# A change to a kernel

A Trainium2 kernel in raw Bass. Each change is traced through the code before it is run; then its result is given, and at the end why.

## The inputs

From the reference program:

~~~python
kernel_name = 'mk_sandwich_d1_jaxref_r4_343e3b'
_drawn_inputs = setup_inputs
def setup_inputs(seed: int=0):
    np.random.seed(seed)
    _w = jnp.asarray
    def _L0_attn_setup():
        import jax, jax.numpy as jnp
        import numpy as np
        H = 16
        G = 4
        THETA = 10000.0
        def _rope(x, cos, sin):
            x0 = x[..., ::2]
            x1 = x[..., 1::2]
            r0 = x0 * cos - x1 * sin
            r1 = x0 * sin + x1 * cos
            return jnp.stack([r0, r1], axis=-1).reshape(x.shape)
        key = jax.random.key(seed)
        ks = jax.random.split(key, 5)
        B, S, D = (2, 512, 256)
        return {'x': jax.random.normal(ks[0], (B, S, D), jnp.float32), 'Wq': jax.random.normal(ks[1], (D, D), jnp.float32) * 0.02, 'Wk': jax.random.normal(ks[2], (D, D // G), jnp.float32) * 0.02, 'Wv': jax.random.normal(ks[3], (D, D // G), jnp.float32) * 0.02, 'Wo': jax.random.normal(ks[4], (D, D), jnp.float32) * 0.02}
    _L0_attn_in = _L0_attn_setup()
    def _L0_ffn_setup():
        import jax, jax.numpy as jnp
        import numpy as np
        THRESH_FACTOR = 0.7
        def ternary_quantize(w):
            delta = THRESH_FACTOR * jnp.mean(jnp.abs(w))
            return jnp.where(w > delta, 1.0, jnp.where(w < -delta, -1.0, 0.0)).astype(w.dtype)
        key = jax.random.key(seed)
        k1, k2, k3 = jax.random.split(key, 3)
        B, S, D_IN, D_OUT = (8, 1024, 256, 256)
        inp = {'input': jax.random.normal(k1, (B, S, D_IN), dtype=jnp.float32), 'weight': jax.random.normal(k2, (D_OUT, D_IN), dtype=jnp.float32) * (1.0 / np.sqrt(D_IN)), 'alpha': jnp.ones((1,), dtype=jnp.float32), 'bias': jax.random.normal(k3, (D_OUT,), dtype=jnp.float32) * (1.0 / np.sqrt(D_IN))}
        return inp
    _L0_ffn_in = _L0_ffn_setup()
    _d = {'L0_attn_x': _L0_attn_in['x'], 'L0_attn_Wq': _L0_attn_in['Wq'], 'L0_attn_Wk': _L0_attn_in['Wk'], 'L0_attn_Wv': _L0_attn_in['Wv'], 'L0_attn_Wo': _L0_attn_in['Wo'], 'L0_ffn_weight': _L0_ffn_in['weight'], 'L0_ffn_alpha': _L0_ffn_in['alpha'], 'L0_ffn_bias': _L0_ffn_in['bias']}
    _x0 = _d['L0_attn_x']
    _d['L0_attn_x'] = jax.random.normal(jax.random.fold_in(jax.random.key(seed), 1), (8, 1024, 256), dtype=_x0.dtype)
    del _x0
    return _d
def setup_inputs(seed=0):
    import zlib
    import numpy as np
    out = dict(_drawn_inputs(seed))
    spreads = {}
    factors = {'L0_attn_Wq': 3.738, 'L0_attn_Wk': 3.697, 'L0_ffn_bias': 8.0}
    for name, (base, spread) in spreads.items():
        noise = np.random.default_rng([zlib.crc32(name.encode()), seed]).standard_normal(out[name].shape)
        drawn = base * np.exp(spread * noise) if base else spread * noise
        out[name] = jnp.asarray(drawn.astype(out[name].dtype))
    for name, factor in factors.items():
        out[name] = (out[name] * factor).astype(out[name].dtype)
    return out
~~~

## The kernel

This version passes the check below. Parts that the changes do not touch are left out, as marked.

~~~python
import concourse.bass as bass
from concourse import mybir
from contextlib import ExitStack
F32 = mybir.dt.float32
F16 = mybir.dt.float16
I32 = mybir.dt.int32
ALU = mybir.AluOpType
ACT = mybir.ActivationFunctionType
AX = mybir.AxisListType
P = 128
B, S, D = 8, 1024, 256
H, HKV = 16, 4
G = H // HKV
HD = D // H
NPAIR = HD // 2
HALF = S // 2
KT = S // P
ST = HALF // P
DT = D // P
# ... lines 20 to 28 left out
MROWS = 2
# ... lines 30 to 38 left out
LAG = 2
STEPS = HKV * KT
# ... lines 41 to 45 left out
VCOLS = 2 * HD
# ... lines 47 to 56 left out
EPI = {8: [("WO", 0, 1)], 9: [("WO", 1, 1)], 10: [("WO", 2, 1)], 11: [("WO", 3, 1)],
       20: [("HT", 0)], 22: [("HT", 1)], 25: [("FF", 0, 2)], 27: [("FF", 2, 2)]}
EPI_ALONE = {8: [("WO", 0, 1)], 9: [("WO", 1, 1)], 10: [("WO", 2, 1)], 11: [("WO", 3, 1)],
# ... lines 60 to 62 left out
A_MOM, Y_MOM, F_MOM = (9, 10, 11, 11), (15, 15, 16, 16), (27, 27, 30, 30)
INVERT, SPREAD, SCALED = {22: 0, 4: -1}, {22: 0, 4: -1}, {27: 0, 7: -1}
X_NORM_FIRST, X_NORM, A_NORM, Y_NORM, F_NORM = 8, 18, 12, 17, 31
ACT_SPLIT, BIAS = {21: 0, 23: 1}, {26: (0, 1), 28: (2, 3)}
# ... lines 67 to 91 left out
class Half:
    def __init__(self, b, qc, scores=True, maxima=STEPS, turned=range(1, HKV + 1), pro=None, pro1=None,
                 epi=None, late=None, rot=None, base=0, first=0, steps=STEPS, load_x=None, mom=None, flush=True):
        self.b, self.qc = b, qc
        self.scores = scores
        self.maxima = maxima
        self.turned = turned
        self.pro = pro
        self.pro1 = pro1
        self.epi = epi
        self.base = base
        self.first = first
        self.steps = range(first, steps)
# ... lines 105 to 107 left out
        self.mom = mom
        self.early = pro is not None and mom is not None
        self.x_mom = X_MOM_FIRST if self.early else X_MOM
        self.x_norm = X_NORM_FIRST if self.early else X_NORM
        self.x_load = X_LOAD_FIRST if self.early else X_LOAD
        self.x_split = X_SPLIT_FIRST if self.early else X_SPLIT
# ... lines 114 to 119 stand in the diff
        n = 0
        for s in self.steps:
            for i, j in enumerate(JORDER):
                if scores:
# ... lines 124 to 129 left out
    def turns(self, s):
        return s % KT == TURN and s // KT + 1 in self.turned
    def jobs(self, s):
        out = [("MT", s // KT)] if self.turns(s) else []
        if self.pro is not None:
            out += (PRO_ALONE if self.alone else PRO_EARLY if self.early else PRO).get(s, [])
# ... lines 136 to 142 stand in the diff
    def values_at(self, s):
        kinds = [job[0] for job in self.jobs_behind(s, 1)]
        if kinds and "XT" not in kinds and "HT" not in kinds:
            return {3: ALL}
        return {1: (0, 1), 3: (1, 2)}
    def jobs_behind(self, s, i):
        if i == 1 and self.scores:
            return [job for job in self.jobs(s) if job[0] != "MT"]
        if i == 3:
            return [job for job in self.jobs(s) if job[0] == "MT" or not self.scores]
# ... lines 153 to 157 left out
def sandwich_kernel(nc, x, wq, wk, wv, wo, wf, alpha, bias, rope_q, rope_k, out):
    ctx = ExitStack()
    with ctx:
        def sb(name, shape, dt):
            return ctx.enter_context(nc.sbuf_tensor(name, shape, dt))
        def sem(name):
            return ctx.enter_context(nc.semaphore(name))
# ... lines 165 to 184 left out
        heads = sb("heads", [P, 2, HALF], F32)
        pairs = sb("pairs", [P, DT, HALF], F32)
# ... lines 187 to 190 left out
        attnT = sb("attnT", [P, DT, HALF], F32)
# ... lines 192 to 195 left out
        wq_in = sb("wq_in", [P, DT, D], F32)
# ... lines 197 to 213 left out
        ident = sb("ident", [P, P], F32)
# ... lines 215 to 219 left out
        m_half = sb("m_half", [P, KT], F32)
        def stats(name, n):
            return (sb(f"{name}_bn", [P, n, 6], F32), sb(f"{name}_mv", [P, n, 2], F32),
                    sb(f"{name}_nm", [P, n], F32), sb(f"{name}_ve", [P, n], F32),
                    sb(f"{name}_rs", [P, n], F32), sem(f"{name}_joined"))
        st_x, st_a, st_y, st_f = stats("sx", KT), stats("sa", ST), stats("sy", ST), stats("sf", ST)
# ... lines 226 to 231 stand in the diff
        consts = sem("consts")
        w_cols = sem("w_cols")
        w_high = sem("w_high")
        w_parted = sem("w_parted")
# ... lines 236 to 246 left out
        x_first = [sem(f"x_first{n}") for n in range(KT // XT_TILES)]
        res_loaded = sem("res_loaded")
        ring_full = sem("ring_full")
        ring_read = sem("ring_read")
        max_full = sem("max_full")
        max_read = sem("max_read")
        max_split = sem("max_split")
        max_loaded = sem("max_loaded")
        pv_step = sem("pv_step")
        heads_read = sem("heads_read")
        heads_moved = sem("heads_moved")
# ... lines 258 to 263 stand in the diff
        y_mom = sem("y_mom")
        f_mom = sem("f_mom")
        x_norm = sem("x_norm")
        a_norm = sem("a_norm")
        y_added = sem("y_added")
        y_norm = sem("y_norm")
# ... lines 270 to 283 left out
        divided = sem("divided")
        last_added = sem("last_added")
        stored = sem("stored")
        def schedule(half, eng, prepare=None):
# ... lines 288 to 299 left out
            for b in range(B - 2):
                h = Half(b, 1, pro1=b + 1, epi=(b, 0), late=(b - 1, 1) if b > 0 else None, rot=(b + 1, 0),
                         base=at, mom=b + 2)
                half(h)
                at += h.count
                h = Half(b + 1, 0, pro=b + 2, epi=(b, 1), late=(b, 0), rot=(b + 1, 1),
                         base=at, load_x=b + 3 if b + 3 < B else None)
# ... lines 307 to 319 left out
        def at_least(eng, s, value):
            if not isinstance(value, int) or value > 0:
                eng.wait_ge(s, value)
        def root(eng, st, n, norm):
            eng.tensor_tensor(st[4][:, :], st[3][:, :], m_half[:, 0:n], ALU.pow).then_inc(norm, 1)
        def join(eng, st, n, mom, nth):
            bn, mv, nm, ve, _, joined = st
            at = nth * JOIN_OPS
            eng.wait_ge(mom, (nth + 1) * n)
# ... lines 329 to 332 left out
            eng.tensor_scalar(nm[:, :], mv[:, :, 0], -0.5, None, ALU.mult).then_inc(joined, 1)
            eng.tensor_scalar(ve[:, :], ve[:, :], 1.0 / D, EPS, ALU.mult, ALU.add).then_inc(joined, 1)
            eng.tensor_scalar(mv[:, :, 1], mv[:, :, 1], 0.5, None, ALU.mult).then_inc(joined, 1)
            eng.wait_ge(joined, at + 6)
            eng.tensor_tensor(mv[:, :, 1], mv[:, :, 1], mv[:, :, 1], ALU.mult).then_inc(joined, 1)
# ... lines 338 to 340 left out
        def normalise(eng, dst, src, st, n, norm, nth, per):
            _, _, nm, _, rs, _ = st
            eng.wait_ge(norm, RAISED + nth * per + 1)
# ... lines 344 to 372 left out
        def rotate_q(eng, h, row, a):
# ... lines 374 to 381 left out
            eng.tensor_tensor(rot_mul[:, 3, :], odd, cs[:, 0, :], ALU.mult).then_inc(rot_step, 1)
# ... lines 383 to 404 left out
        def split_x(eng, h, n):
# ... lines 406 to 410 left out
            eng.wait_ge(ring_full, h.base)
# ... lines 412 to 414 left out
        def split_weights(eng):
# ... lines 416 to 421 left out
            for src, dst in ((q, wq_parts), (k, wk_parts)):
                eng.tensor_tensor(dst[:, 1, :, :, :].rearrange("p t e n -> p (t e n)"), src,
                                  dst[:, 0, :, :, :].rearrange("p t e n -> p (t e n)"), ALU.subtract).then_inc(w_parted, 1)
        def norm_attention(eng, nth):
            normalise(eng, act, act, st_a, ST, a_norm, nth, ST + 1)
            eng.wait_ge(res_loaded, (nth + 1) * 16)
            for t in range(ST):
                eng.wait_ge(a_norm, RAISED + nth * (ST + 1) + 2 + t)
                eng.tensor_tensor(res[:, t, :], res[:, t, :], act[:, t, :], ALU.add).then_inc(y_added, 1)
        def split_act(eng, h, nth, dt):
            eng.wait_ge(ring_read, h.done("HT", dt))
            eng.tensor_copy(act_parts[:, 0, dt, :], actT[:, dt, :]).then_inc(act_part, 1)
            eng.wait_ge(act_part, nth * DT + dt + 1)
            eng.tensor_tensor(act_parts[:, 1, dt, :], actT[:, dt, :], act_parts[:, 0, dt, :], ALU.subtract)\
               .then_inc(act_split, 1)
        def add_bias(eng, h, tiles):
            for t in tiles:
                eng.wait_ge(ring_read, h.done("FF", t, 1) if h.alone else h.done("FF", t // 2 * 2, 2))
                eng.tensor_tensor(act[:, t, :], act[:, t, :], bias_sb[:, :], ALU.add).then_inc(biased, 1)
# ... lines 441 to 449 left out
        def scale_heads(eng, h, pair):
            eng.wait_ge(inv_spread, (h.pair0 + pair + 1) * 16)
            if pair < 0:
                eng.wait_ge(ring_full, h.base)
            elif h.epi is not None:
                eng.wait_ge(ring_full, h.done("WO", ST - 1, 1))
            eng.tensor_tensor(attnT[:, pair % DT, :], pairs[:, pair % DT, :], inv_rows[:, pair % DT, :], ALU.mult)\
               .then_inc(divided, 1)
        def roots(eng, h, s):
            if h.mom is not None and s == h.x_norm:
                join(eng, st_x, KT, x_mom, h.mom)
# ... lines 461 to 467 stand in the diff
                            eng.wait_ge(mom, (nth + 2) * ST + 2)
                        else:
# ... lines 470 to 476 stand in the diff
            if h.pro is not None:
                if s in h.x_split:
                    for n in h.x_split[s]:
                        split_x(eng, h, n)
            if h.rot is not None and s == Q_ROT:
                rotate_q(eng, h, *h.rot)
                split_q(eng, *h.rot)
            if h.pro1 is not None and s == 1 - LEAD:
                rotate_q(eng, h, h.pro1, 1)
                split_q(eng, h.pro1, 1)
# ... lines 487 to 500 stand in the diff
            if h.epi is not None:
                if s == F_NORM:
                    norm_forward(eng, h, nth)
        block = ctx.enter_context(nc.Block())
        @block.sync
        def _(eng):
# ... lines 507 to 511 left out
            for dst, src in ((wk_in, wk), (wq_in, wq)):
# ... lines 513 to 547 left out
            def swap_k(h):
                eng.wait_ge(ring_read, h.done("K", 1) if h.alone else h.done("K"))
# ... lines 550 to 565 left out
            def move_heads(h, g):
                eng.wait_ge(heads_read, h.group0 + g + 1)
# ... lines 568 to 571 left out
                eng.dma_start(sums[r:r + P // 2, g // 2 % 2, :], heads[1:P:VCOLS, g % 2, :])\
                   .then_inc(heads_moved, 16)
                eng.dma_start(pairs[r:r + P // 2, g // 2 % 2, :], heads[0:P:2, g % 2, :])\
                   .then_inc(heads_moved, 16)
            def store_inverses(h, pair):
                eng.wait_ge(inverted, h.pair0 + pair + 1)
                eng.dma_start(inv_dram[pair % DT, :, :].rearrange("j (k n) -> (j k) n", n=FOLD),
                              inv_sums[:, pair % DT, :]).then_inc(inv_stored, 16)
            def spread_inverses(h, pair):
                at_least(eng, divided, h.pair0 + pair)
                eng.wait_ge(inv_stored, (h.pair0 + pair + 1) * 16)
                eng.dma_start(inv_rows[:, pair % DT, :],
                              inv_dram[pair % DT, :, :].unsqueeze(1).broadcast_to([2 * G, HD, HALF]))\
                   .then_inc(inv_spread, 16)
            def half(h):
                if h.load_x is not None and h.pro is None:
                    eng.wait_ge(ring_full, h.base)
                    load_x(h.load_x)
                if h.scores or h.flush:
                    eng.wait_ge(ring_full, h.base)
# ... lines 592 to 598 stand in the diff
                        eng.wait_ge(f_norm, RAISED + (lb * 2 + lq + 1) * (ST + 2))
                        eng.dma_start(out[lb, lq * HALF:(lq + 1) * HALF, :].rearrange("(t p) d -> p t d", p=P),
                                      res[:, :, :]).then_inc(stored, 16)
                    if h.epi is not None and s == RES_LOAD:
                        load_res(*h.epi)
# ... lines 604 to 610 stand in the diff
                    if h.rot is not None and s == Q_STAGE:
                        stage_q(*h.rot)
                    if h.rot is not None and s == Q_LOAD:
                        load_q(*h.rot)
                    if h.turns(s):
                        nxt = h.qc * HKV + s // KT + 1
                        qc, g = nxt // HKV % 2, nxt % HKV
                        eng.wait_ge(ring_read, h.done("MT", s // KT))
                        for side in range(2):
# ... lines 620 to 626 stand in the diff
                        take_k(h.b + 1, s // KT - 1)
                    if h.pro is not None and s == K_SWAP:
                        swap_k(h)
                    if h.pro is not None and s == K_STAGE:
                        stage_k(h.pro)
                    if h.epi is not None and s == STEPS - 1 and h.alone:
                        eb, eq = h.epi
# ... lines 634 to 637 left out
                if h.alone and h.pro is not None:
# ... lines 639 to 648 left out
        def _(eng):
            for s in (x_norm, a_norm, y_norm, f_norm):
                eng.sem_inc(s, RAISED)
            eng.memset(ident[:, :], 0.0).then_inc(consts, 1)
            eng.memset(ident_h[:, :], 0.0).then_inc(consts, 1)
            eng.wait_ge(consts, 2)
            for m in (ident, ident_h):
                eng.affine_select(out=m[:, :], in_=m[:, :], compare_op=ALU.not_equal, fill=1.0, base=0,
# ... lines 657 to 661 left out
            eng.wait_ge(consts, CONSTS)
            def take_v(h, b, g):
                eng.tensor_copy(v_cols[:, g, :, :].rearrange("p k (c v) -> p k c v", v=2)[:, :, :, 0], v_next[:, :, g * HD:(g + 1) * HD])\
# ... lines 665 to 670 stand in the diff
                    if h.scores and h.qc == 1 and s in V_TAKEN and h.b is not LAST:
                        eng.wait_ge(ring_read, h.done("V", 3))
                        for g in V_TAKEN[s]:
                            eng.wait_ge(pv_step, (h.group0 + g + 1) * KT)
                            take_v(h, h.b + 1, g)
                    if h.alone and h.pro is not None and s == Q_ROT_FIRST:
# ... lines 677 to 681 left out
                    if h.alone and h.pro is not None and s == h.x_norm:
# ... lines 683 to 690 left out
        def _(eng):
# ... lines 692 to 711 left out
            def move(dst, src, unit=1.0):
                eng.activation(dst, src, ACT.Copy, scale=unit).then_inc(ring_read, 1)
            def columns(part):
                return (part[0] * HALF // 2, (part[0] + 1) * HALF // 2) if part else (0, HALF)
            def half(h):
                n = 0
                for s in h.steps:
                    if h.alone and h.pro is not None and s == 24:
                        stage_first_q()
# ... lines 721 to 726 stand in the diff
                        if i == 2 and (s + LEAD) % KT == 0 and h.first < s <= h.maxima:
                            high_max(h, (s + LEAD) // KT - 1)
                        if h.scores:
                            eng.wait_ge(ring_full, h.done("ST", s, j))
                            eng.activation(probs[:, s % PSLOTS, j, :], ring[:, (h.base + n) % RING, :], ACT.Exp,
# ... lines 732 to 734 left out
            def high_max(h, g):
                nth, par = h.group0 + g, g % 2
                eng.wait_ge(max_read, (nth + 1) * G * ST)
                if h.scores:
                    eng.wait_ge(ring_full, h.done("MT", g - 3) if g >= 3 else h.base)
                rows = row_max[:, par, :].rearrange("p (r n) -> p r n", r=2)
                eng.activation(max_parts[:, par, :, 0, :], rows, ACT.Copy, scale=1.0 / ROW_UNIT).then_inc(max_split, 1)
            def copy_jobs(h, jobs, n):
                for job in jobs:
                    kind, a = job[0], job[1:]
                    src = ring[:, (h.base + n) % RING, :]
                    eng.wait_ge(ring_full, h.done(*job))
# ... lines 747 to 753 left out
                    elif kind == "K":
                        if h.pro > 0:
                            eng.wait_ge(rot_step, rot_at(h.pro - 1, "K") + 2)
# ... lines 757 to 769 left out
                    elif kind == "HT":
                        eng.activation(actT[:, a[0], :], src, ACT.Copy, scale=ACT_UNIT).then_inc(ring_read, 1)
                    elif kind == "WO":
                        eng.wait_ge(f_norm, RAISED + (h.epi[0] * 2 + h.epi[1]) * (ST + 2))
# ... lines 774 to 780 left out
            def read_heads(h, g):
                nth = h.group0 + g
                eng.wait_ge(pv_step, (nth + 1) * KT)
                at_least(eng, heads_moved, (nth - 1) * 32)
                eng.activation(heads[:, g % 2, :], pv[:, :], ACT.Copy).then_inc(heads_read, 1)
            schedule(half, eng, prepare)
        @block.tensor
        def _(eng):
            eng.wait_ge(consts, CONSTS_FIRST)
            def warm(n):
                for _ in range(n):
                    eng.matmul(smax[:, 0, 0, 0:P], ident[:, :], ident[:, :], start=True, stop=True)
# ... lines 793 to 796 left out
            for dt in range(DT):
                mm = eng.matmul(smax[:, 1, 1, 0:HKV * HD], ones[:, :], wf_neg[:, dt, 0:HKV * HD],
                                start=(dt == 0), stop=(dt == DT - 1))
            mm.then_inc(summed, 1)
# ... lines 801 to 804 left out
            def maxima(h, g, part, side, c):
# ... lines 806 to 819 left out
                mm = eng.matmul(smax[:, side, c, :],
                                q_rows[at:to, qc, kv * KVP + jp, qt * P:(qt + 1) * P],
                                k_rows[at:to, kv, c * 512:(c + 1) * 512], start=True, stop=True)
                if c == 1:
                    mm.then_inc(max_full, 1)
            def values(h, s, first, last):
                step = h.group0 * KT + s
                g, kt = s // KT % HKV, s % KT
                if first == 0:
# ... lines 829 to 832 left out
                    if s >= 0:
                        eng.wait_ge(ring_read, h.done("ST", s, G - 1))
                    else:
                        eng.wait_ge(ring_read, h.base)
                cols = slice(first * HALF // 2, last * HALF // 2)
                for j in range(G):
                    mm = eng.matmul(pv[j * VCOLS:(j + 1) * VCOLS, cols], v_cols[:, g, kt, :],
                                    probs[:, s % PSLOTS, j, cols], start=(kt == 0 and first == 0),
                                    stop=(kt == KT - 1), skip_group_check=True)
                if last == 2:
                    mm.then_inc(pv_step, 1)
            def half(h):
                n = 0
                for s in h.steps:
# ... lines 847 to 853 stand in the diff
                            maxima(h, mg, mkt, 1 - i // 2, i % 2)
                        if h.scores:
                            if i == 0 and kt == 0:
                                eng.wait_ge(max_loaded, (h.group0 + g + 1) * 32)
                            at_least(eng, ring_read, h.ring_free(n))
                            at, to = j % 2 * SIDE, j % 2 * SIDE + SROWS
                            eng.matmul(ring[:, (h.base + n) % RING, :],
                                       k_rows[at:to, g, kt * P:(kt + 1) * P],
                                       q_rows[at:to, h.qc, g * KVP + j // 2, :], start=True, stop=True)\
                               .then_inc(ring_full, 1)
                            n += 1
                        if i == 1:
                            n = projections(h, h.jobs_behind(s, i), n)
                        if i in parts:
# ... lines 868 to 873 stand in the diff
                    dst = ring[:, (h.base + n) % RING, :]
                    at_least(eng, ring_read, h.ring_free(n))
                    if kind == "MT":
                        nth = h.group0 + a[0] + 1
                        par = (a[0] + 1) % 2
                        eng.wait_ge(max_split, (nth + 1) * 2)
                        mm = eng.transpose(dst[0:MROWS * G * ST, 0:P // 2].bitcast(F16),
                                           max_parts[:, par, :, :, :].rearrange("p r m n -> p (r m n)"),
                                           ident_h[:, :])
                    elif kind == "XT":
                        eng.wait_ge(x_norm, RAISED + (h.pro + 1) * (KT + 1))
                        for t in range(ST):
                            mm = eng.transpose(dst[:, t * P:(t + 1) * P],
                                               x_in[:, a[1] * ST + t, a[0] * P:(a[0] + 1) * P],
                                               ident[:, :])
                    elif kind == "K":
                        if h.alone:
                            eng.wait_ge(w_cols, 6 * DT)
                        if h.alone and a[0] == 0:
                            eng.wait_ge(abs_done, 1)
                            eng.matmul(smax[:, 0, 1, 0:1], ones[:, :], abs_sum[:, :], start=True, stop=True).then_inc(w_prep, 1)
# ... lines 895 to 898 left out
                        else:
                            eng.wait_ge(w_parted, 2)
                            eng.wait_ge(x_parted, h.pro * len(XT_JOBS))
                            products = [(wk_parts[:, wm, dt, :, :], x_parts[:, xm, dt, :])
                                        for xm, wm in PRODUCTS for dt in range(DT)]
                        first, last = (a[0] * HALF // 2, (a[0] + 1) * HALF // 2) if a else (0, HALF)
                        for k, (w, xs) in enumerate(products):
                            for half_of, eo in ((0, 0), (0, 1), (1, 0), (1, 1)):
                                tile = (half_of * 2 + eo) * NPAIR * HKV
                                mm = eng.matmul(dst[tile:tile + NPAIR * HKV, 0:last - first], w[:, eo, :],
                                                xs[:, half_of * HALF + first:half_of * HALF + last],
                                                start=(k == 0), stop=(k == len(products) - 1),
                                                skip_group_check=True)
                    elif kind == "Q" and h.alone:
                        at = a[0] * HALF + a[2] * HALF // 2
                        for dt in range(DT):
                            mm = eng.matmul(dst[:, 0:HALF // 2],
                                            wq_sb[:, dt, a[1], :, :, :].rearrange("p i r h -> p (i r h)"),
                                            xT[:, dt, at:at + HALF // 2], start=(dt == 0), stop=(dt == DT - 1))
                    elif kind == "Q":
                        eng.wait_ge(w_parted, 2)
                        eng.wait_ge(x_parted, (h.pro1 if a[0] else h.pro) * len(XT_JOBS))
                        at = a[0] * HALF
                        for k, (xm, wm) in enumerate(PRODUCTS):
                            for dt in range(DT):
                                mm = eng.matmul(dst[:, :], wq_parts[:, wm, dt, a[1], :], x_parts[:, xm, dt, at:at + HALF],
                                                start=(k + dt == 0), stop=(k == len(PRODUCTS) - 1 and dt == DT - 1))
                    elif kind == "WT":
                        eng.wait_ge(w_prep, WP_TURNED - 1)
                        for dt in range(DT):
                            for ot in range(DT):
                                mm = eng.transpose(dst[:, dt * D + ot * P:dt * D + (ot + 1) * P],
                                                   wf_tern[:, ot, dt * P:(dt + 1) * P], ident[:, :])
                    elif kind == "V":
                        if h.alone and a[0] == 0:
                            eng.wait_ge(proj_loaded, 3 * 16)
                        for t in range(2):
                            for dt in range(DT):
                                at = (2 * a[0] + t) * P
                                mm = eng.matmul(dst[:, t * HKV * HD:(t + 1) * HKV * HD],
                                                xT[:, dt, at:at + P], wv_sb[:, dt, :],
                                                start=(dt == 0), stop=(dt == DT - 1))
                    elif kind == "HT":
                        eng.wait_ge(y_norm, RAISED + (h.epi[0] * 2 + h.epi[1] + 1) * (ST + 1))
                        for t in range(ST):
# ... lines 944 to 950 stand in the diff
                    elif kind == "FF":
                        eng.wait_ge(act_split, (h.epi[0] * 2 + h.epi[1] + 1) * SPLIT_ACT)
                        for t in range(a[1]):
                            for k in range(2 * DT):
                                m, dt = k // DT, k % DT
                                at = (a[0] + t) * P
                                mm = eng.matmul(dst[:, t * D:(t + 1) * D], act_parts[:, m, dt, at:at + P],
                                                wfT[:, dt, :], start=(k == 0), stop=(k == 2 * DT - 1))
                    mm.then_inc(ring_full, 1)
# ... lines 960 to 963 left out
        def _(eng):
            def part_columns():
                for dt in range(DT):
                    for eo in range(2):
                        for side in range(2):
                            eng.tensor_scalar(wq_sb[:, dt, eo, :, side, :],
                                              wq_in[:, dt, :].rearrange("p (h r i e) -> p r e i h", h=NPH, r=2, e=2)[:, side, eo],
                                              scales[:, 0:1], W_UNIT, ALU.mult, ALU.mult).then_inc(w_cols, 1)
                        eng.tensor_scalar(wk_sb[:, dt, eo, :, :],
                                          wk_in[:, dt, :].rearrange("p (h i e) -> p e i h", h=HKV, e=2)[:, eo],
                                          scales[:, 1:2], W_UNIT, ALU.mult, ALU.mult).then_inc(w_cols, 1)
            def square_weights():
                eng.wait_ge(w_loaded, 2 * 16)
                eng.tensor_tensor(wf_tern[:, :, :], wq_in[:, :, :], wq_in[:, :, :], ALU.mult).then_inc(squared, 1)
                eng.tensor_tensor(wf_neg[:, :, 0:HKV * HD], wk_in[:, :, :], wk_in[:, :, :], ALU.mult)\
                   .then_inc(squared, 1)
            def measure_weights():
                eng.wait_ge(summed, 1)
                eng.tensor_reduce(norms[:, 0:1], smax[:, 1, 0, 0:D], AX.X, ALU.max).then_inc(normed, 1)
                eng.tensor_reduce(norms[:, 1:2], smax[:, 1, 1, 0:HKV * HD], AX.X, ALU.max).then_inc(normed, 1)
                eng.wait_ge(normed, 2)
                eng.tensor_scalar(norms[:, :], norms[:, :], NORM_LEAST, None, ALU.max).then_inc(normed, 2)
            def scale_weights():
                eng.wait_ge(rooted, 1)
                eng.tensor_scalar(units[:, :], units[:, :], ENTRY_MOST, None, ALU.mult).then_inc(scaled, 1)
# ... lines 989 to 993 left out
                eng.tensor_tensor(exp_unit[:, :], scales[:, 0:1], scales[:, 1:2], ALU.mult).then_inc(scaled, 1)
                eng.wait_ge(scaled, 3)
                eng.reciprocal(exp_unit[:, :], exp_unit[:, :]).then_inc(scaled, 1)
                eng.wait_ge(scaled, 4)
                eng.tensor_scalar(exp_unit[:, :], exp_unit[:, :], 1.25, None, ALU.mult).then_inc(scaled, 1)
# ... lines 999 to 1002 left out
                eng.tensor_scalar(exp_unit[:, :], exp_unit[:, :], SCALE, None, ALU.mult).then_inc(scaled, 1)
            def prepare_forward():
# ... lines 1005 to 1011 left out
                eng.tensor_scalar(delta[:, 1:2], delta[:, 0:1], -1.0, None, ALU.mult).then_inc(w_prep, 1)
# ... lines 1013 to 1020 left out
            def join_here(st, n, mom, nth):
                bn, mv, nm, ve = st[:4]
                at = (nth + 1) * n
                eng.wait_ge(mom, at)
                for i in range(n):
                    eng.bn_aggr(mv[:, i, :], bn[:, i, :]).then_inc(mom, 1)
                eng.wait_ge(mom, at + n)
                eng.tensor_scalar(nm[:, :], mv[:, :, 0], -1.0, None, ALU.mult).then_inc(mom, 1)
                eng.tensor_scalar(ve[:, :], mv[:, :, 1], EPS, None, ALU.add).then_inc(mom, 1)
            def due(s, when, first, last):
                at = when.index(s) if s in when else 0
                return range(at + min(first, when.count(s)), at + min(last, when.count(s)))
            def statistics(h, s, first, last):
                if h.mom is not None:
                    for t in due(s, h.x_mom, first, last):
                        if h.mom == 0:
                            eng.wait_ge(x_first[t // XT_TILES], 16)
                        elif t == 0:
                            eng.wait_ge(x_loaded, h.mom * 16)
                            eng.wait_ge(x_norm, RAISED + h.mom * (KT + 1))
                        eng.bn_stats(st_x[0][:, t, :], x_in[:, t, :]).then_inc(x_mom, 1)
# ... lines 1042 to 1062 stand in the diff
                    eng.bn_stats(st_f[0][:, t, :], act[:, t, :]).then_inc(f_mom, 1)
                    if h.alone and t == ST - 1:
                        join_here(st_f, ST, f_mom, nth)
            def reduce_max(h, g, unit):
                eng.wait_ge(max_full, (h.group0 + g) * G * ST + unit + 1)
                side, at = 1 - unit % 2, (1 - unit % 2) * KVP * ST + unit // 2
                eng.tensor_reduce(row_max[:, g % 2, at:at + 1],
                                  smax[:, side, :, :].rearrange("p c n -> p (c n)"),
                                  AX.X, ALU.max).then_inc(max_read, 1)
            def invert(h, pair):
                eng.wait_ge(heads_moved, (h.pair0 + pair + 1) * 2 * 32)
                eng.reciprocal(inv_sums[:, pair % DT, :], sums[:, pair % DT, :]).then_inc(inverted, 1)
            def split_max(h, g):
# ... lines 1076 to 1078 left out
                eng.scalar_tensor_tensor(max_parts[:, par, :, 1, :], rows, 1.0 / ROW_UNIT, max_parts[:, par, :, 0, :],
                                         ALU.mult, ALU.subtract).then_inc(max_split, 1)
            def half(h):
                for s in h.steps:
                    g, part = (s + LEAD) // KT, (s + LEAD) % KT
                    room = h.between_units(s)
                    if s < h.maxima:
                        if part == 0:
                            at_least(eng, max_split, (h.group0 + g - 1) * 2)
                        reduce_max(h, g, 2 * part)
                        statistics(h, s, 0, room)
                        reduce_max(h, g, 2 * part + 1)
                        if part == 0 and s > h.first:
                            split_max(h, g - 1)
                    else:
# ... lines 1094 to 1100 stand in the diff
                    statistics(h, s, room, KT)
                    if h.alone and h.pro is not None:
                        if s == h.x_norm - 1:
                            square_weights()
# ... lines 1105 to 1114 left out
                            eng.wait_ge(rot_first, 3)
                            eng.wait_ge(rot_other, 3)
                            eng.sem_inc(rot_step, ROT_OPS[1])
                            split_q(eng, 0, 0)
# ... lines 1119 to 1125 stand in the diff
CONSTS = 8
CONSTS_FIRST = 6
WP_TURNED = 7
def rope_tables():
# ... lines 1130 to 1154 left out
~~~

## The check

Each version is built for the chip and then run in the instruction-level simulator with its race detector on. The run must end, and the outputs must be finite and agree with the reference within bounds. A version can fail by a data race, a semaphore race, a deadlock, NaN or inf, wrong values, a read of memory that it has not written, or a refusal by the build. The simulator fills memory that was never written with NaN and refuses most reads of bytes that still belong to an earlier tile.

## Change 1, to the kernel above

~~~diff
--- before.py
+++ after.py
@@ -114,6 +114,8 @@
         self.flush = flush
         self.alone = not scores and not maxima
         self.very_first = scores and not flush
+        self.behind = 1 if scores and epi is not None and pro is None and pro1 is None else 0
+        self.last = self.alone and epi is not None
         self.group0 = b * NGROUP + qc * HKV
         self.pair0 = b * (NGROUP // 2) + qc * (HKV // 2)
         self.place = {}
@@ -136,7 +138,7 @@
         if self.pro1 is not None:
             out += (PRO1 if self.scores else PRO1_ALONE if self.alone else {}).get(s, [])
         if self.epi is not None:
-            out += (EPI_ALONE if self.alone else EPI).get(s, [])
+            out += (EPI_ALONE if self.alone else EPI).get(s - self.behind, [])
         return out
     def between_units(self, s):
         return max((ROOM.get(job[0], 0) for job in self.jobs_behind(s, 1)), default=0)
@@ -226,6 +228,11 @@
         ring = ctx.enter_context(nc.psum_tensor("ring", [P, RING, 512], F32))
         smax = ctx.enter_context(nc.psum_tensor("smax", [P, 2, 2, 512], F32))
         pv = ctx.enter_context(nc.psum_tensor("pv", [P, 512], F32))
+        fold_out = smax[:, 0, 1, 0:2 * P]
+        picked = smax[P // 2:P, 1, 0, :]
+        inv_out = smax[:, 1, 1, :]
+        pick_rows = wq_in[:, 0, :].rearrange("p (c j d) -> p c j d", c=ST, j=G)
+        inv_fold = wq_in[:, 1, :]
         w_loaded = sem("w_loaded")
         proj_loaded = sem("proj_loaded")
         late_loaded = sem("late_loaded")
@@ -258,6 +265,13 @@
         inverted = sem("inverted")
         inv_stored = sem("inv_stored")
         inv_spread = sem("inv_spread")
+        sums_folded = sem("sums_folded")
+        sums_inverted = sem("sums_inverted")
+        last_picked = sem("last_picked")
+        last_paired = sem("last_paired")
+        pick_made = sem("pick_made")
+        inverses_out = sem("inverses_out")
+        tile_scaled = sem("tile_scaled")
         v_ready = sem("v_ready")
         x_mom = sem("x_mom")
         a_mom = sem("a_mom")
@@ -461,7 +475,8 @@
                 root(eng, st_x, KT, x_norm)
             if h.epi is not None:
                 nth = h.epi[0] * 2 + h.epi[1]
-                for at, st, mom, norm in ((A_NORM, st_a, a_mom, a_norm), (Y_NORM, st_y, y_mom, y_norm),
+                for at, st, mom, norm in ((A_NORM + h.behind, st_a, a_mom, a_norm),
+                                          (Y_NORM + h.behind, st_y, y_mom, y_norm),
                                           (F_NORM, st_f, f_mom, f_norm)):
                     if s == at:
                         if h.alone:
@@ -470,7 +485,7 @@
                             join(eng, st, ST, mom, nth)
                         root(eng, st, ST, norm)
         def between(eng, h, s):
-            if s in SCALED and (h.scores if SCALED[s] >= 0 else h.flush):
+            if s in SCALED and (h.scores if SCALED[s] >= 0 else h.flush and not h.last):
                 scale_heads(eng, h, SCALED[s])
             if h.mom is not None and s == h.x_norm:
                 normalise(eng, x_in, x_in, st_x, KT, x_norm, h.mom, KT + 1)
@@ -487,14 +502,14 @@
                 split_weights(eng)
             if h.epi is not None:
                 nth = h.epi[0] * 2 + h.epi[1]
-                if s == A_NORM:
+                if s == A_NORM + h.behind:
                     norm_attention(eng, nth)
-                if s == Y_NORM:
+                if s == Y_NORM + h.behind:
                     normalise(eng, act, res, st_y, ST, y_norm, nth, ST + 1)
-                if s in ACT_SPLIT:
-                    split_act(eng, h, nth, ACT_SPLIT[s])
-                if s in BIAS:
-                    add_bias(eng, h, BIAS[s])
+                if s - h.behind in ACT_SPLIT:
+                    split_act(eng, h, nth, ACT_SPLIT[s - h.behind])
+                if s - h.behind in BIAS:
+                    add_bias(eng, h, BIAS[s - h.behind])
             if h.pro is not None and s == K_ROT:
                 rotate_k(eng, h)
                 split_k(eng, h.pro, rot_out[:, 0, :])
@@ -592,7 +607,7 @@
                 if h.scores and h.qc == 0 and h.flush:
                     take_k(h.b, HKV - 1)
                 for s in h.steps:
-                    if s % KT == LAG and ((s > LAG and h.scores) or (s == LAG and h.flush)):
+                    if s % KT == LAG and ((s > LAG and h.scores) or (s == LAG and h.flush and not h.last)):
                         move_heads(h, s // KT - 1)
                     if h.late is not None and s == STORE:
                         lb, lq = h.late
@@ -604,7 +619,7 @@
                     if h.load_x is not None and h.pro is not None and s == h.x_load:
                         eng.wait_ge(ring_full, h.done("XT", 1, 1))
                         load_x(h.load_x)
-                    if s in INVERT and (h.scores if INVERT[s] >= 0 else h.flush):
+                    if s in INVERT and (h.scores if INVERT[s] >= 0 else h.flush and not h.last):
                         store_inverses(h, INVERT[s])
                     if s == Q_LOAD_FIRST and h.very_first:
                         load_q(h.b, 1)
@@ -620,7 +635,7 @@
                             eng.dma_start(q_rows[side * SIDE + KROWS:side * SIDE + SROWS, qc, g * KVP:(g + 1) * KVP, :],
                                           max_rows[side * MROWS * KVP * ST:(side + 1) * MROWS * KVP * ST, nxt % 2, :])\
                                .then_inc(max_loaded, 16)
-                    if s in SPREAD and (h.scores if SPREAD[s] >= 0 else h.flush):
+                    if s in SPREAD and (h.scores if SPREAD[s] >= 0 else h.flush and not h.last):
                         spread_inverses(h, SPREAD[s])
                     if h.scores and h.qc == 1 and s % KT == 0 and s > 0 and h.b is not LAST:
                         eng.wait_ge(ring_full, h.done("ST", s - 1, G - 1))
@@ -665,6 +680,10 @@
                    .then_inc(v_ready, 1)
             def half(h):
                 for s in h.steps:
+                    if h.last and s == 0:
+                        eng.wait_ge(w_parted, 2)
+                        eng.tensor_copy(pick_rows, ident[:, :].rearrange("p (c j r) -> p c j r", c=ST, j=G)[:, :, :, 0:1]
+                                        .broadcast_to([P, ST, G, HD])).then_inc(pick_made, 1)
                     if h.scores and h.flush and h.qc == 0 and s == 3:
                         eng.wait_ge(pv_step, h.group0 * KT)
                         take_v(h, h.b, HKV - 1)
@@ -721,6 +740,10 @@
                         load_first_q()
                     if s % KT == LAG and ((s > LAG and h.scores) or (s == LAG and h.flush)):
                         read_heads(h, s // KT - 1)
+                    if h.last and s == LAG:
+                        eng.wait_ge(last_picked, 1)
+                        at_least(eng, divided, h.pair0 - 2)
+                        eng.activation(pairs[P // 2:P, 1, :], picked, ACT.Copy).then_inc(last_paired, 1)
                     if h.scores:
                         at_least(eng, pv_step, h.group0 * KT + s - PSLOTS + 1)
                     for i, j in enumerate(JORDER):
@@ -847,7 +870,17 @@
                     g, kt = s // KT, s % KT
                     mg, mkt = (s + LEAD) // KT, (s + LEAD) % KT
                     parts = h.values_at(s) if (h.scores and s >= LAG) or (h.flush and s < LAG) else {}
-                    if h.alone and h.epi is not None and s in WARM_AT:
+                    if h.last and s == 0:
+                        eng.wait_ge(max_read, h.group0 * G * ST)
+                        fold_sums(h, 0)
+                        eng.wait_ge(pick_made, 1)
+                        put_inverses(0)
+                    if h.last and s == LAG:
+                        fold_sums(h, 1)
+                        eng.matmul(picked, ident[:, 0:P:2], heads[:, 1, :], start=True, stop=True).then_inc(last_picked, 1)
+                        warm(WARM_FOLD)
+                        put_inverses(1)
+                    if h.last and s in WARM_AT:
                         warm(WARM_AT[s])
                     for i, j in enumerate(JORDER):
                         if s < h.maxima:
@@ -868,6 +901,19 @@
                             values(h, s - LAG, *parts[i])
                         if i != 1:
                             n = projections(h, h.jobs_behind(s, i), n)
+            def fold_sums(h, which):
+                eng.wait_ge(heads_read, h.group0 - 1 + which)
+                for c in range(ST):
+                    mm = eng.matmul(fold_out[c * VCOLS:(c + 1) * VCOLS, which * P:(which + 1) * P], ident[:, 1:P:G],
+                                    heads[:, which, c * P:(c + 1) * P], start=True, stop=True, skip_group_check=True)
+                mm.then_inc(sums_folded, 1)
+            def put_inverses(which):
+                eng.wait_ge(sums_inverted, 1 + which)
+                at = which * P // 2
+                for t in range(ST):
+                    eng.matmul(inv_out[at:at + P // 2, t * P:(t + 1) * P], pick_rows[:, t, :, :].rearrange("p j d -> p (j d)"),
+                               inv_fold[:, which * P:(which + 1) * P], start=True, stop=True, skip_group_check=True)\
+                       .then_inc(inverses_out, 1)
             def projections(h, jobs, n):
                 for job in jobs:
                     kind, a = job[0], job[1:]
@@ -944,7 +990,9 @@
                             mm = eng.transpose(dst[:, t * P:(t + 1) * P],
                                                act[:, t, a[0] * P:(a[0] + 1) * P], ident[:, :])
                     elif kind == "WO":
-                        eng.wait_ge(divided, (h.epi[0] * 2 + h.epi[1] + 1) * 2)
+                        eng.wait_ge(divided, (h.epi[0] * 2 + h.epi[1] + 1) * 2 - (1 if h.alone else 0))
+                        if h.alone:
+                            eng.wait_ge(tile_scaled, a[0] + 1)
                         for dt in range(DT):
                             mm = eng.matmul(dst[:, 0:D], attnT[:, dt, a[0] * P:(a[0] + 1) * P],
                                             wo_sb[:, dt, :], start=(dt == 0), stop=(dt == DT - 1))
@@ -1042,21 +1090,21 @@
                 if h.epi is None:
                     return
                 nth = h.epi[0] * 2 + h.epi[1]
-                for t in due(s, A_MOM, first, last):
+                for t in due(s - h.behind, A_MOM, first, last):
                     if t == 0:
                         eng.wait_ge(a_norm, RAISED + nth * (ST + 1))
                     eng.wait_ge(ring_read, h.done("WO", t, 1))
                     eng.bn_stats(st_a[0][:, t, :], act[:, t, :]).then_inc(a_mom, 1)
                     if h.alone and t == ST - 1:
                         join_here(st_a, ST, a_mom, nth)
-                for t in due(s, Y_MOM, first, last):
+                for t in due(s - h.behind, Y_MOM, first, last):
                     if t == 0:
                         eng.wait_ge(y_norm, RAISED + nth * (ST + 1))
                     eng.wait_ge(y_added, nth * ST + t + 1)
                     eng.bn_stats(st_y[0][:, t, :], res[:, t, :]).then_inc(y_mom, 1)
                     if h.alone and t == ST - 1:
                         join_here(st_y, ST, y_mom, nth)
-                for t in due(s, F_MOM, first, last):
+                for t in due(s - h.behind, F_MOM, first, last):
                     if t == 0:
                         eng.wait_ge(f_norm, RAISED + nth * (ST + 2))
                     eng.wait_ge(biased, nth * ST + t + 1)
@@ -1094,7 +1142,20 @@
                         statistics(h, s, 0, room)
                         if s == h.maxima and s > h.first:
                             split_max(h, g - 1)
-                    if s in INVERT and (h.scores if INVERT[s] >= 0 else h.flush):
+                    if h.last and s in (0, LAG):
+                        which = s // LAG
+                        eng.wait_ge(sums_folded, 1 + which)
+                        eng.reciprocal(inv_fold[:, which * P:(which + 1) * P], fold_out[:, which * P:(which + 1) * P])\
+                           .then_inc(sums_inverted, 1)
+                    if h.last and s == LAG:
+                        eng.wait_ge(heads_moved, (h.group0 - 1) * 32)
+                        eng.wait_ge(last_paired, 1)
+                        eng.wait_ge(ring_full, h.base)
+                        eng.wait_ge(inverses_out, 2 * ST)
+                        for t in range(ST):
+                            eng.tensor_tensor(attnT[:, 1, t * P:(t + 1) * P], pairs[:, 1, t * P:(t + 1) * P],
+                                              inv_out[:, t * P:(t + 1) * P], ALU.mult).then_inc(tile_scaled, 1)
+                    if s in INVERT and (h.scores if INVERT[s] >= 0 else h.flush and not h.last):
                         invert(h, INVERT[s])
                     if h.alone and h.epi is not None:
                         between(eng, h, s)
@@ -1119,7 +1180,8 @@
             schedule(half, eng)
 WARM = 14
 WARM_BEHIND = 10
-WARM_AT = {2: 44, 12: 38, 22: 16}
+WARM_FOLD = 8
+WARM_AT = {12: 38, 22: 16}
 NORM_LEAST = 1e-30
 ENTRY_MOST = 724.0
 RAISED = 1
~~~

### Trace

1. The hunks in order.
- `Half`: new `behind` (1 for a scoring half with `epi` and neither `pro` nor `pro1`) and `last`, both set before `place` is built.
- `jobs`: EPI is looked up at `s - behind`.
- Views: `fold_out` (smax bank [0,1]), `picked` (bank [1,0], partitions 64-127), `inv_out` (bank [1,1]), `pick_rows` (wq_in[:,0]), `inv_fold` (wq_in[:,1]). Seven semaphores.
- `roots` and `between`: A, Y, ACT_SPLIT and BIAS move by `behind`; F_NORM stays. The last half loses `scale_heads(-1)`.
- Sync: the last half loses its head move, inverse store and spread.
- GpSimd: fills `pick_rows`. Scalar: copies `picked` to `pairs[64:128,1]`.
- Tensor: `fold_sums`, picked, `put_inverses`, new WO waits. Vector: moments moved, reciprocals, four tile products, no `invert`. `WARM_AT` loses step 2.

2. Shift by `behind`. WO goes 8..11 to 9..12, HT to 21 and 23, FF to 26 and 28. `place` counts through `jobs`, so `h.done(...)` follows on every engine. A_MOM becomes (10,11,12,12) and A_NORM 13; Y_MOM (16,16,17,17), Y_NORM 18; splits 22 and 24; bias 27 and 29. Each consumer keeps its distance from its job.

3. Does the unshifted F_NORM deadlock? F_MOM becomes (28,28,31,31) and F_NORM is 31. The last `bn_stats` on Vector waits for `biased`, raised by step 29 of `between`. The join waits `eng.wait_ge(mom, (nth + 1) * n)` for Vector's step 31. `between` is called on Vector only for an alone half, elsewhere another engine joins, and Vector's step 31 needs nothing from that join. Closed.

4. Can a moment placed between two maxima block Tensor? At step 12, the moments for t = 2 and 3 wait for WO copies. WO 3 is issued at i = 1 of step 12, ahead of the maxima at i = 2, and needs no later reduction. At step 28 the first bias comes from FF at 26. The same relation holds as before the shift. Closed.

5. PV split. `values_at` gives `{3: ALL}` with WO or FF and two parts with HT. At step 26, kt = 0 for the values, now all at i = 3; `start=(kt == 0 and first == 0)` is issued once and covers both halves. HT steps 21 and 23 have kt 3 and 5. Closed.

6. Last half counts. Taking the last half to follow b = 7, qc = 1, group0 = 64 and pair0 = 32. `fold_sums(0)` waits for `heads_read` 63, which is group 62 (g = 2, slot 0). `fold_sums(1)` waits for 64: group 63, slot 1, copied by `read_heads` at LAG after `pv_step` 512. Tensor issues values for s - LAG = -2 and -1 at steps 0 and 1, before its step 2 block. No cycle.

7. Fold shapes. `ident[:, 1:P:G]` has columns 1,5,...,125, which is 32. Output c*32..c*32+31, 128 columns, from `heads[:, which, c*128:...]`. Row m holds heads partition 1+4m, and m = 8j gives 32j+1, the row that `heads[1:P:VCOLS]` named as the sum. All 128 rows are written before the reciprocal. `start=True` clears bits, not data, of the bank and written quadrants, per the Trainium skill's PSUM page; nothing accumulates here.

8. Could another odd row be zero, making inf and then inf times 0 in `put_inverses`? Rows 5, 9 and so on come from odd columns of v_cols, while `take_v` writes only index 0 of v. Their fill stands in omitted lines. The printed code shows no zero there, so no failure can be drawn from it, but this stays a residual risk.

9. Picker. `ident` viewed as (c 4, j 4, r 8), taken at r = 0 and broadcast to d = 16, gives pick_rows[p,t,j,d] = 1 only for p = 32t + 8j. The size is 4*4*16 = 256 = D. The product gives 64 rows j*16+d with the inverse of tile t, head j. They land at partition 0 or 64, columns t*128. `picked` takes even rows 0,2,...,126 to partitions 64-127, order j*16+d, matching the DMA `heads[0:P:2]`. Legal column positions; both operands fp32.

10. Reuse of wq_in. GpSimd waits `w_parted` 2, which follows the subtractions made from the scaled weights. The printed readers of wq_in, `square_weights` and `part_columns`, are on Vector and precede them, since K waits `w_cols` and later the parted weights. `inv_fold` is written on Vector much later, behind its wait for `sums_folded`, which Tensor raises after its own wait for `w_cols`. No late reader is printed. The omitted lines of `split_weights` would hold the `w_cols` wait.

11. PSUM banks. Before the first fold Tensor waits `max_read` 64*16 = 1024, all reductions, so Vector has left smax. Tensor's fold 1 shares the bank with reciprocal 0, but `put_inverses(0)` waited `sums_inverted` 1 first. Reciprocal 1 reads after `sums_folded` 2, and Tensor then uses [1,0], [0,0] for warm and, after `sums_inverted` 2, [1,1]. Scalar reads [1,0] after `last_picked`; later warm writes [0,0] only. Vector reads [1,1] after `inverses_out` 8 = 2*ST. No two engines meet in a bank.

12. `pairs` and `attnT`. Scalar waits `divided` >= 30: pair 29, the last user of slot 1, has been multiplied. Rows 0-63 come by DMA, and Vector waits `heads_moved` 63*32 = 2016, the total ever issued now that the final move is gone, so a partial DMA count cannot pass it. Rows 64-127 are covered by `last_paired`. `attnT[:,1]` was last read by an earlier WO; `ring_full >= h.base` covers it.

13. WO waits. Pairs 0..30 give `divided` 31, and (7*2+1+1)*2 - 1 = 31. `tile_scaled` a[0]+1 reaches 4. The starting alone half has no `epi`, so it issues no WO. A wait on the former 32 is gone. Columns written by a later product are disjoint from the tile WO reads.

14. Cycle over pick_made? Tensor at 0 waits for GpSimd, which must end its step 31: that needs Vector's step 31 moments. Vector's own step 0 block waits only for `sums_folded` 1, raised before the pick wait. At step 2 Vector waits for fold 2, `last_paired` and `inverses_out`; Scalar needs `last_picked`, issued before `put_inverses(1)`, whose reciprocal comes before Vector's longer waits. Closed.

15. Removed work. `invert`, `store_inverses`, `spread_inverses` and `scale_heads` for the last pair all go together with the same `not h.last`, so nobody waits for 32 of those. `read_heads` stays. The `move_heads` exclusion only lowers the final count.

16. Operands. The tile product has one PSUM input; the reciprocal goes PSUM to SBUF on Vector; GpSimd touches SBUF only; Scalar writes fp32 SBUF. All allowed.

17. Weighing. No fault follows from the printed lines. The riskiest access is the reuse of smax banks beside reciprocals and copies, closed by `eng.wait_ge(sums_inverted, 1 + which)` and `eng.wait_ge(inverses_out, 2 * ST)`. The open risks are the fill of v_cols' odd columns and omitted users of wq_in. The forecast is a pass.

Verdict before the run: it passes the check (chance of passing: 82 in 100).

### Result

The version passed the check. It also gave the right result on a Trainium2 chip.

## Why change 1 passed

A near version failed with a data race:

~~~text
PsumBankConflict: PSUM bank conflict (core 0): DVE READ(smax) and the earlier PE WRITE(smax) both use PSUM bank 6, partitions 64-95, and nothing orders them: the earlier instruction is PE instruction #8806 and engine DVE is only synchronized with PE instructions through #8803.
Prior Instruction I-22393 :  PE Matmult out=[dt.float32@smax_set+132992:[[2048, 64], [1, 128]]] in=[dt.float32@wq_in_set+384:[[512, 128], [1, 128]], dt.float32@wq_in_set+192:[[512, 128], [1, 64]]] start_tensor_calc=True stop_tensor_calc=True tile_size=(128, 64) tile_position=(0, 64)  update:S[inverses_out]++1
[cut]
~~~

From that version to this one:

~~~diff
--- before.py
+++ after.py
@@ -1152,6 +1152,6 @@
                         eng.wait_ge(last_paired, 1)
                         eng.wait_ge(ring_full, h.base)
+                        eng.wait_ge(inverses_out, 2 * ST)
                         for t in range(ST):
-                            eng.wait_ge(inverses_out, ST + t + 1)
                             eng.tensor_tensor(attnT[:, 1, t * P:(t + 1) * P], pairs[:, 1, t * P:(t + 1) * P],
                                               inv_out[:, t * P:(t + 1) * P], ALU.mult).then_inc(tile_scaled, 1)
~~~

The easiest place to break is the last half's division, where Vector reads `inv_out`, which is `smax[:, 1, 1, :]`, while Tensor fills it with four matmuls per `put_inverses` call. `eng.wait_ge(inverses_out, 2 * ST)` makes Vector wait for all 8 before its first product.

The near version waited for `ST + t + 1` inside the loop. At t = 0 that is 5, the first matmul of `put_inverses(1)`. In the message, the matmul's operand offsets 384 and 192 give which = 1 and t = 3. Its output offset 132992 is 64 * 2048 + 1920, where 1920 = 1536 + 3 * 128. So #8806 is the fourth matmul of that call, and #8803 the first: Vector was ordered only through count 5. The reader is likely the t = 0 product, since the message does not print it.

Vector's columns 0-127 were complete and disjoint from the columns being written, so the data dependency held; the bank did not. The rule comes from the message and from the Trainium skill's PSUM page: two engines must not be in the same bank and 32-partition quadrant at once, even at different addresses. The skill page reports a hardware error and wrong reads for this, so the near version would likely harm a chip run (not run there).

Before the products, the other smax sharing in the last half is ordered by `max_read` (against the earlier reductions), `sums_folded`, `sums_inverted` and `last_picked`.

The trace in hindsight. The forecast was right. Step 11 decided it: it carried "Vector reads [1,1] after `inverses_out` 8 = 2*ST", and step 17 named that wait among the closing lines. It did not spell out that a wait per tile would satisfy the data and still break the bank rule. The recounts hold: group0 64, `max_read` 1024, `heads_read` 63 and 64, `heads_moved` 2016, `divided` 30 and 31. Step 8 rested on the unseen fill of the odd columns of `v_cols`, and step 10 on unseen users of `wq_in`; the pass shows that neither spoils the checked result, and the chip run gave the right result too. Steps 6 and 13 took the form of the last half from left-out schedule lines.

To carry over. When a change lets Vector read a PSUM bank that Tensor fills with several matmuls, check that the first read waits for the last write to that bank and quadrant, or that the later writes wait for the read, and not only that the read waits for the matmul that wrote the columns being read.
